# A change to a kernel

A Trainium2 kernel in raw Bass. Each change is traced through the code before it is run; then its result is given, and at the end why.

## The kernel

This version passes the check below. Parts that the changes do not touch are left out, as marked.

~~~python
from contextlib import ExitStack, contextmanager
import concourse.bass as bass
from concourse import mybir
F32 = mybir.dt.float32
BF16 = mybir.dt.bfloat16
I32 = mybir.dt.int32
U32 = mybir.dt.uint32
ALU = mybir.AluOpType
ACT = mybir.ActivationFunctionType
AX = mybir.AxisListType
IMAGES, SIDE, C = 4, 16, 192
TOKENS = SIDE * SIDE
P = 128
TILES = IMAGES * TOKENS // P
PAIR = 2
PT = PAIR * TOKENS // P
PN = PAIR * TOKENS
HEADS, HD = 12, 16
CH = C // 2
VW = HD + 1
WS = 14
WN = WS * WS
WINDOWS = 4
QSCALE = HD ** -0.5
# ... lines 25 to 29 left out
SORTED_TILES = {E: PICKS + E - 1 for E in (16, 8)}
SLOT_TILES = SORTED_TILES[16]
assert SLOT_TILES == SORTED_TILES[8] + TILES
WINDOW_BOX = [(0, 14, 0, 14), (0, 14, 14, 2), (14, 2, 0, 14), (14, 2, 14, 2)]
WINDOW_AT = [0, 196, 224, 252]
class Chain:
    def __init__(self, eng, sem):
        self.eng, self.sem, self.n = eng, sem, 0
    def free(self, ins):
        self.n += 1
        ins.then_inc(self.sem, 1)
    def wait(self):
        self.eng.wait_ge(self.sem, self.n)
# ... lines 43 to 49 left out
def stage(nc, names):
    sems = []
    def sem(name):
        sems.append(nc.alloc_semaphore(name=unique(names, name)))
        return sems[-1]
# ... lines 55 to 69 left out
    for _ in range(4):
# ... lines 71 to 98 left out
def dense(nc, out, lhs, rhs, n_rows=(CH, CH)):
    for k, rows in enumerate(n_rows):
        ins = nc.tensor.matmul(out, lhs(k, rows), rhs(k, rows), start=(k == 0), stop=(k == 1))
    return ins
BIASED = (CH, CH + 1)
def relative_setup(nc, env, w, windows):
    with stage(nc, env.names) as (block, sem):
# ... lines 106 to 108 left out
        def _(sp):
            for dst, src in w.loads:
                sp.dma_start(dst, src).then_inc(loaded, 16)
            sp.wait_ge(loaded, 16 * len(w.loads))
        @block.gpsimd
        def _(pool):
            chain = Chain(pool, filled)
# ... lines 116 to 121 stand in the diff
        if not windows:
            @block.tensor
            def _(pe):
                pe.wait_ge(loaded, 16 * len(w.loads))
                for n in range(2):
                    ins = nc.tensor.matmul(env.banks[0:CH, n, 0:TOKENS], w.rel[:, n, :], w.shrink[:, :],
                                           start=True, stop=True)
                ins.then_inc(win_made, 1)
        @block.vector
        def _(dve):
            chain = Chain(dve, steps)
            dve.wait_ge(loaded, 16 * len(w.loads))
# ... lines 134 to 150 left out
            chain.wait()
def relative_project(nc, env, w, ip, windows):
    R, xn, banks, ident = env.R, env.xn, env.banks, env.ident
    n_vjobs = 8 if windows else PT
    with stage(nc, env.names) as (block, sem):
        steps = sem("steps")
        normed, turned, xT_ready = sem("normed"), sem("turned"), sem("xT_ready")
# ... lines 158 to 163 stand in the diff
            chain(nc.vector.tensor_copy(R[:, :, :], env.X[:, bass.ds(ip * PT, PT), :]))
            if windows:
                normalise(nc, chain, env.s, xn, R, 1e-5, True)
            dve.sem_inc(normed, 1)
            if not windows:
# ... lines 169 to 172 left out
                chain.wait()
# ... lines 174 to 185 left out
                dve.sem_inc(affine_ready, 1)
            for g in range(6):
                dve.wait_ge(k_done, g + 1)
                src = banks[:, 4 + g % 4, :]
                if windows:
                    for n, (h0, nh, w0, nw) in enumerate(WINDOW_BOX):
                        real = src.rearrange("p (m a b) -> p m a b", m=PAIR, b=SIDE)[:, :, h0:h0 + nh, w0:w0 + nw]
                        dst = w.K[:, g, :, n * WN:(n + 1) * WN].rearrange("p m (a b) -> p m a b", b=WS)[:, :, 0:nh, 0:nw]
                        hot = w.hot[:, n * WN:(n + 1) * WN].rearrange("p (a b) -> p a b", b=WS)[:, None, 0:nh, 0:nw]
                        ins = nc.vector.tensor_tensor(dst, real, hot.to_broadcast([P, PAIR, nh, nw]), ALU.add)
                else:
                    for m in range(PAIR):
# ... lines 198 to 203 stand in the diff
            for c in range(2):
                act.wait_ge(turned, c + 1)
                if windows:
                    nc.scalar.activation(w.xT[0:CH, c, :], banks[0:CH, c, :], ACT.Identity,
                                         bias=w.nb[:, c:c + 1], scale=w.nw[:, c:c + 1]).then_inc(xT_ready, 1)
# ... lines 209 to 216 left out
            for a in range(2 + n_vjobs + 6):
                act.wait_ge(a_done, a + 1)
# ... lines 219 to 221 left out
                elif a < 2 + n_vjobs:
                    j = a - 2
                    if windows:
                        ins = nc.scalar.activation(w.V[0:98, 2 * j:2 * j + 2, :, 0:HD],
                                                   bank[0:98, 0:2 * C].rearrange("p (n h d) -> p n h d", n=2, d=HD), ACT.Copy)
# ... lines 227 to 240 stand in the diff
            @block.gpsimd
            def _(pool):
                chain = Chain(pool, xw_steps)
                pool.wait_ge(xT_ready, 2)
                for c in range(2):
                    for n, (h0, nh, w0, nw) in enumerate(WINDOW_BOX):
                        for m in range(PAIR):
                            src = w.xT[0:CH, c, m * TOKENS:(m + 1) * TOKENS].rearrange("p (a b) -> p a b", b=SIDE)
                            dst = w.xw[0:CH, c, m, n * WN:(n + 1) * WN].rearrange("p (a b) -> p a b", b=WS)
                            chain(nc.gpsimd.tensor_copy(dst[:, 0:nh, 0:nw], src[:, h0:h0 + nh, w0:w0 + nw]))
                pool.sem_inc(xw_ready, 1)
        @block.tensor
        def _(pe):
# ... lines 254 to 268 left out
            def values(j):
# ... lines 270 to 275 left out
                else:
                    for n in range(2):
                        m, at = divmod((2 * j + n) * 98, WINDOWS * WN)
                        ins = dense(nc, banks[0:98, a % 4, n * C:(n + 1) * C], lambda k, r: w.xw[0:r, k, m, at:at + 98],
                                    lambda k, r: w.wv[0:r, k, :], BIASED)
                ins.then_inc(a_done, 1)
# ... lines 282 to 287 stand in the diff
                for r in range(SIDE):
# ... lines 289 to 293 left out
                ins.then_inc(a_done, 1)
# ... lines 295 to 304 left out
class Layout:
# ... lines 306 to 313 stand in the diff
        return {"windows": WN, "full": TOKENS, "causal": (t + 1) * P}[self.kind]
    def chunk(self):
        return 98 if self.kind == "windows" else P
    def chunks(self, t):
        return self.width(t) // self.chunk()
    def parts(self, t):
# ... lines 320 to 331 stand in the diff
        h0, nh, w0, nw = WINDOW_BOX[window]
        if window == 0:
            h0, nh = 7 * t, 7
# ... lines 335 to 353 stand in the diff
        return self.w.V[:, m * 2 + c, h * self.w.kv_heads // HEADS, :]
def attend(nc, env, w, kind):
    R, banks, ident = env.R, env.banks, env.ident
    lay = Layout(kind, w)
    HP = HEADS // 2
    units = [(m, t, hp) for m in range(PAIR) for t in range(lay.tiles) for hp in range(HP)]
    U = len(units)
    ck = lay.chunk()
    with stage(nc, env.names) as (block, sem):
        scores_ready, max_ready, exp_ready = sem("scores_ready"), sem("max_ready"), sem("exp_ready")
        turned, copied, pv_done = sem("turned"), sem("copied"), sem("pv_done")
        normed, o_turned, OT_ready = sem("normed"), sem("o_turned"), sem("OT_ready")
        O_out, om_turned = sem("O_out"), sem("om_turned")
# ... lines 367 to 371 left out
        def S(u):
            return banks[:, u % 3, :].rearrange("p (h k) -> p h k", h=2)
        def PTb(u):
            return banks[:, 3 + u % 2, :].rearrange("p (s q) -> p s q", q=P)
        def O(tile):
            return banks[:, 5 + tile % 2, 0:3 * P].rearrange("p (g q) -> p g q", q=P)
        OM = banks[:, 7, 0:3 * P].rearrange("p (h d) -> p h d", d=32)
        @block.tensor
        def _(pe):
            for s in range(U + 9):
                if s < U:
# ... lines 383 to 397 stand in the diff
                    rows = lay.rows(t)
                    pe.wait_ge(exp_ready, u + 1)
                    if u >= 2:
                        pe.wait_ge(copied, u - 1)
                    for hh in range(2):
                        for c in range(lay.chunks(t)):
# ... lines 404 to 424 stand in the diff
                    rows = lay.rows(t)
                    pe.wait_ge(O_out, tile + 1)
# ... lines 427 to 452 left out
        def _(act):
            for s in range(U + 9):
# ... lines 455 to 465 left out
                tile = ends_tile(s - 4)
# ... lines 467 to 473 stand in the diff
                tile = ends_tile(s - 7)
                if tile is not None:
                    m, t, _ = units[s - 7]
                    act.wait_ge(o_turned, tile + 1)
                    for r0, rn, win in lay.parts(t):
                        for c in range(2):
                            src = banks[0:CH, 7, c * P + r0:c * P + r0 + rn]
# ... lines 481 to 486 left out
        def _(dve):
            chain = Chain(dve, steps)
            for s in range(U + 9):
                if s < U:
                    _, t, _ = units[s]
                    rows = lay.rows(t)
                    dve.wait_ge(scores_ready, s + 1)
# ... lines 494 to 498 left out
                if 0 <= u < U:
# ... lines 500 to 508 stand in the diff
                    rows = lay.rows(t)
# ... lines 510 to 513 left out
                    nc.vector.tensor_tensor(w.On[0:rows, tile % 2, :].rearrange("p (h d) -> p h d", d=HD),
                                            OM[0:rows, :, 0:HD],
                                            w.rsum[0:rows, tile % 2, :, None].to_broadcast([rows, HEADS, HD]),
                                            ALU.mult).then_inc(normed, 1)
                m = ends_image(s - 9)
                if m is not None:
                    dve.wait_ge(projected, m + 1)
                    r = R[:, 2 * m:2 * m + 2, :]
                    nc.vector.tensor_tensor(r, r, banks[:, 7, 0:2 * C].rearrange("p (t c) -> p t c", c=C),
                                            ALU.add).then_inc(added, 1)
            dve.wait_ge(added, PAIR)
# ... lines 525 to 529 left out
        chain(nc.vector.tensor_copy(x, env.R[:, :, :]))
# ... lines 531 to 542 stand in the diff
            chain(nc.vector.tensor_copy(R[:, :, :], env.X[:, bass.ds(ip * PT, PT), :]))
            normalise(nc, chain, env.s, xn, R, 1e-5, True)
            if base_ln:
                chain(nc.vector.tensor_copy(R[:, :, :], xn[:, :, :]))
# ... lines 547 to 615 stand in the diff
        @block.sync
        def _(sp):
            for dst, src in w.loads:
                sp.dma_start(dst, src).then_inc(loaded, 16)
            for dst, src in w.late_loads:
                sp.dma_start(dst, src).then_inc(w.late_loaded, 16)
            sp.wait_ge(loaded, 16 * len(w.loads))
        @block.gpsimd
        def _(pool):
            chain = Chain(pool, filled)
# ... lines 626 to 632 stand in the diff
    with stage(nc, env.names) as (block, sem):
# ... lines 634 to 637 left out
        def _(dve):
            chain = Chain(dve, steps)
            normalise(nc, chain, env.s, xn, R, 1e-5, not gated)
            dve.sem_inc(normed, 1)
# ... lines 642 to 690 left out
    R, xn, banks, ident, E = env.R, env.xn, env.banks, env.ident, w.experts
# ... lines 692 to 722 left out
        def _(pool):
            pool.wait_ge(normed, 1)
            nc.gpsimd.tensor_copy(w.M[:, bass.ds(ip * PT, PT), :], xn[:, :, :]).then_inc(kept, 1)
            pool.wait_ge(kept, 1)
        @block.scalar
        def _(act):
            for c in range(2):
                act.wait_ge(turned, c + 1)
                nc.scalar.activation(w.xT[0:CH, c, :], banks[0:CH, c, :],
                                     ACT.Identity if first else ACT.Copy,
                                     scale=w.nw2[:, c:c + 1] if first else 1.0).then_inc(xT_ready, 1)
            act.wait_ge(margin_ready, 1)
            nc.scalar.activation(w.margin[:, :], w.margin[:, :], ACT.Exp).then_inc(exp_done, 1)
        @block.tensor
        def _(pe):
            pe.wait_ge(normed, 1)
            turn_tiles(nc, banks, xn, ident, turned)
            pe.wait_ge(xT_ready, 2)
            for t in range(PT):
                ins = dense(nc, banks[:, 2, t * E:(t + 1) * E], lambda k, r: w.xT[0:r, k, t * P:(t + 1) * P],
                            lambda k, r: w.wr[0:r, k, :], w.r_rows)
            ins.then_inc(logits_done, 1)
def running_sum(nc, chain, bufs, n, at):
    src, dst = bufs
# ... lines 747 to 751 left out
        src, dst, s = dst, src, 2 * s
    return src
def sort_tokens(nc, env, w):
    banks, E = env.banks, w.experts
    with stage(nc, env.names) as (block, sem):
# ... lines 757 to 790 left out
        def _(pe):
            pe.wait_ge(picked, 1)
            hit = w.hit16[:, :, :].rearrange("p a e -> p (a e)")
            nc.tensor.matmul(banks[:, 0, 0:PICKS * E], env.above16[:, :], hit, start=True, stop=True)
            nc.tensor.matmul(banks[:, 1, 0:PICKS * E], env.ones16[:, :], hit, start=True, stop=True).then_inc(counted, 1)
        @block.gpsimd
        def _(pool):
            pool.wait_ge(env.slots_zeroed, 16)
            pool.wait_ge(slots_ready, 1)
            for a in range(PICKS):
                nc.gpsimd.indirect_dma_start(
# ... lines 802 to 807 stand in the diff
                sp.wait_ge(env.slots_zeroed, 16)
                dst = env.slots_in[SORTED_TILES[E] * P:, :].rearrange("(t p) c -> p t c", p=P)
                sp.dma_start(dst, w.M[:, :, :]).then_inc(shared_in, 16)
                sp.wait_ge(shared_in, 16)
# ... lines 812 to 826 left out
def experts(nc, env, w):
    banks, ident, E = env.banks, env.ident, w.experts
    NF = EF // P
    with stage(nc, env.names) as (block, sem):
# ... lines 831 to 842 left out
            def load(i, par, half):
                sp.wait_ge(x_turned, i + 1)
                sp.dma_start(w.xin[:, par, :], rows(env.slots_in, i)).then_inc(x_loaded[par], 16)
# ... lines 846 to 855 left out
        def _(pe):
# ... lines 857 to 891 left out
            pe.sem_inc(x_turned, 2)
# ... lines 893 to 899 stand in the diff
            def x_evacuate(i, par, half):
# ... lines 901 to 947 left out
        def _(pool):
            pool.wait_ge(y_stored[0], 16 * ((SLOT_TILES + 1) // 2))
            pool.wait_ge(y_stored[1], 16 * (SLOT_TILES // 2))
            for a in range(PICKS):
                nc.gpsimd.indirect_dma_start(
                    w.picked_y[:, a, :], None, env.slots_out[:, :],
                    bass.IndirectOffsetOnAxis(ap=w.slot_index[:, a:a + 1], axis=0)).then_inc(gathered[a // 4], 16)
class Env:
    pass
def build(nc, d, out):
    ctx = ExitStack()
    env = Env()
    env.names = {}
    def allocator(stack):
        def sb(name, shape, dt=F32):
            return stack.enter_context(nc.sbuf_tensor(unique(env.names, name), shape, dt))
        return sb
    with ctx:
        sb = allocator(ctx)
# ... lines 967 to 973 stand in the diff
        env.slots_in = nc.dram_tensor("slots_in", (SLOT_TILES * P, C), F32, kind="Internal").ap()
        env.slots_out = nc.dram_tensor("slots_out", (SLOT_TILES * P, C), F32, kind="Internal").ap()
        env.slots_zeroed = nc.alloc_semaphore(name="slots_zeroed")
        env.s = Scratch(sb)
        with stage(nc, env.names) as (block, sem):
            loaded, cast, cleared = sem("loaded"), sem("cast"), sem("cleared")
            @block.sync
            def _(sp):
                for dst, src in ((env.X[:], d["x"]), (env.ident[:], d["ident"]), (env.mask[:], d["mask"]),
                                 (env.iota[:], d["iota"])):
                    sp.dma_start(dst, src).then_inc(loaded, 16)
                sp.wait_ge(loaded, 64)
                sp.wait_ge(cleared, 3)
                sp.dma_start(env.slots_in.rearrange("(t p) c -> p t c", p=P),
                             env.zeros[:, None, :].to_broadcast([P, SLOT_TILES, C])).then_inc(env.slots_zeroed, 16)
            @block.vector
            def _(dve):
                nc.vector.memset(env.banks[:, :, :].rearrange("p a b -> p (a b)"), 0.0).then_inc(cleared, 1)
                nc.vector.memset(env.ones[:, :], 1.0).then_inc(cleared, 1)
                nc.vector.memset(env.zeros[:, :], 0.0).then_inc(cleared, 1)
# ... lines 994 to 1005 stand in the diff
        def loader(w, sb):
            w.loads = []
            def load(name, shape, key):
                t = sb(name, shape)
                w.loads.append((t[:], d[key]))
                return t
            return load
        for layer, windows in (("L0", True), ("L1", False)):
            with ExitStack() as stack:
                sb, w = allocator(stack), Env()
                attention_buffers(w, sb)
                load = loader(w, sb)
                w.wq, w.wk = load("wq", [CH + 1, 2, C], layer + "_wq"), load("wk", [CH + 1, 2, 6 * P], layer + "_wk")
                w.wv, w.wo = load("wv", [CH + 1, 2, C], layer + "_wv"), load("wo", [CH + 1, 2, C], layer + "_wo")
# ... lines 1020 to 1026 stand in the diff
                    w.win = load("win", [CH, 2, SIDE, 16], layer + "_win")
                    w.kpad = load("kpad", [P, 6], layer + "_kpad")
# ... lines 1029 to 1032 left out
                    w.K, w.V = sb("K", [P, 6, PAIR, WINDOWS * WN]), sb("V", [98, 8 * PAIR, HEADS, VW])
                    w.xw, w.hT = sb("xw", [CH + 1, 2, PAIR, WINDOWS * WN]), sb("hT", [P, FF // P, PN])
                else:
                    w.win = sb("win", [CH, 2, SIDE, 16])
                    w.rel, w.shrink = load("rel", [63, 2, CH], "L1_rel"), load("shrink", [63, TOKENS], "shrink")
                    w.gavg = load("gavg", [CH, CH], "gavg")
                    w.K, w.V = sb("K", [P, 6, PAIR, TOKENS]), sb("V", [P, PT, HEADS, VW])
# ... lines 1040 to 1051 left out
                            def _(dve):
                                store_residual(nc, Chain(dve, steps), env, ip, False)
        for layer in ("L2a", "L2f", "L3a"):
            experts_stack = ExitStack()
            x = expert_buffers(allocator(experts_stack), nc, d, layer) if layer != "L2a" else None
            with ExitStack() as stack:
                sb, w = allocator(stack), Env()
# ... lines 1059 to 1074 stand in the diff
                    w.w2 = load("w2", [P, FF // P, C], "L3a_w2")
                    w.hT, w.sg = sb("hT", [P, FF // P, PN]), sb("sg", [P, 2, PN])
# ... lines 1077 to 1090 left out
                            def _(dve):
                                store_residual(nc, Chain(dve, steps), env, ip, False)
# ... lines 1093 to 1102 left out
                        def _(pool):
                            chain = Chain(pool, filled)
                            chain(nc.gpsimd.memset(x.xT[CH:CH + 1, 1, :], 1.0))
                            chain(nc.gpsimd.memset(x.tile_expert[:, SORTED_TILES[x.experts]:], x.experts))
# ... lines 1107 to 1121 left out
            def _(sp):
                sp.dma_start(out, env.X[:]).then_inc(written, 16)
                sp.wait_ge(written, 16)
def expert_buffers(sb, nc, d, layer):
    x = Env()
    x.experts, name = (16, "L2f") if layer == "L2f" else (8, "L3f")
# ... lines 1128 to 1132 left out
    x.loads = [(x.wr[:], d[name + "_wr"])]
    x.nw2 = None
    if not x.shared:
# ... lines 1136 to 1145 stand in the diff
    x.logits, x.margin, x.g0, x.g1 = sb("logits", [P, PT, n]), sb("margin", [P, PT]), sb("g0", [P, PT]), sb("g1", [P, PT])
    x.top, x.topi = sb("top", [P, PT, 8]), sb("topi", [P, PT, 8], U32)
# ... lines 1148 to 1152 left out
    x.sum_a, x.sum_b, x.slots = (sb(name, [P, PICKS, n]) for name in ("sum_a", "sum_b", "slots"))
# ... lines 1154 to 1162 left out
def _chunked(np, w, b=None):
    a = np.zeros((CH + 1, 2, w.shape[1]), np.float32)
    a[0:CH] = w.reshape(2, CH, -1).transpose(1, 0, 2)
# ... lines 1166 to 1171 stand in the diff
    out = np.zeros(a.shape[:-1] + (6, 2, 4, HD), np.float32)
    out[..., 1, :] = a.reshape(a.shape[:-1] + (6, 2, HD))
# ... lines 1174 to 1182 left out
    at = (np.arange(n_out, dtype=np.float32) + np.float32(0.5)) * inv - np.float32(0.5)
# ... lines 1184 to 1186 left out
def _constants(np):
# ... lines 1188 to 1200 left out
    window = [(r, k) for r in range(WS) for k in range(WS)]
    c["L0_hot"] = _one_hot_rows(np, window * WINDOWS)
    c["L1_hot"] = _one_hot_rows(np, [(r, k) for r in range(SIDE) for k in range(SIDE)])
    at = np.arange(SIDE)[:, None] - np.arange(SIDE)[None, :] + SIDE - 1
    c["shrink"] = _shrink(np, 63, 2 * SIDE - 1)[:, at.reshape(-1)]
# ... lines 1206 to 1214 stand in the diff
    a["x"] = i["x"].reshape(-1, C)
    for layer, p, names in (("L0", "L0_conv_", ("qkv_w", "qkv_b", "proj_w", "proj_b")),
                            ("L1", "L1_conv_", ("w_qkv", "b_qkv", "w_proj", "b_proj"))):
        w, b, wo, bo = (i[p + n] for n in names)
# ... lines 1219 to 1224 left out
    at = row[:, None] - np.arange(WS)[None, :] + WS - 1
    win = np.zeros((6, HD, 2, SIDE, 16), np.float32)
# ... lines 1227 to 1230 left out
    for n in ("ln1_w", "ln1_b", "ln2_w", "ln2_b"):
        a["L0_" + n] = _columns(i["L0_conv_" + n])
# ... lines 1233 to 1248 stand in the diff
    a["L3a_w2"] = i["L3_attn_w_ffn_w2"].T.reshape(FF // P, P, C).transpose(1, 0, 2)
# ... lines 1250 to 1256 left out
def kernel(**inputs):
# ... lines 1258 to 1262 left out
    dram = {k: nc.dram_tensor("in_" + k, v.shape, F32, kind="ExternalInput").ap() for k, v in arrays.items()}
# ... lines 1264 to 1268 left out
~~~

## The check

Each version is built for the chip and then run in the instruction-level simulator with its race detector on. The run must end, and the outputs must be finite and agree with the reference within bounds. A version can fail by a data race, a semaphore race, a deadlock, NaN or inf, wrong values, a read of memory that it has not written, or a refusal by the build. The simulator fills memory that was never written with NaN and refuses most reads of bytes that still belong to an earlier tile.

## Change 1, to the kernel above

~~~diff
--- before.py
+++ after.py
@@ -116,6 +116,8 @@
             chain(nc.gpsimd.memset(w.V[:, :, :, HD:VW], 1.0))
             chain(nc.gpsimd.memset(w.xT[CH:CH + 1, 1, :], 1.0))
             chain(nc.gpsimd.memset(w.OT[CH:CH + 1, 1, :], 1.0))
+            chain(nc.gpsimd.memset(w.Q[64:P, 0::2, :], 0.0))
+            chain(nc.gpsimd.memset(w.Q[0:64, 1::2, :], 0.0))
             if windows:
                 chain(nc.gpsimd.memset(w.xw[0:CH, :, :, :], 0.0))
                 chain(nc.gpsimd.memset(w.xw[CH:CH + 1, 1, :, :], 1.0))
@@ -158,6 +160,17 @@
         stats_ready, group_ready, affine_ready = sem("stats_ready"), sem("group_ready"), sem("affine_ready")
         xw_ready, xw_steps = sem("xw_ready"), sem("xw_steps")
         a_done, a_out, k_done, k_out = sem("a_done"), sem("a_out"), sem("k_done"), sem("k_out")
+        odd_out = sem("odd_out")
+        def queries_out(copy, g, half):
+            rows = slice(64 * half, 64 * half + 64)
+            bank, q = banks[rows, (2 + n_vjobs + g) % 4, :], w.Q[rows, 2 * g + half, :]
+            if not windows:
+                return copy(q, bank)
+            for n, (h0, nh, w0, nw) in enumerate(WINDOW_BOX):
+                src = bank.rearrange("p (m a b) -> p m a b", m=PAIR, b=SIDE)[:, :, h0:h0 + nh, w0:w0 + nw]
+                dst = q.rearrange("p (m t) -> p m t", m=PAIR)[:, :, WINDOW_AT[n]:WINDOW_AT[n] + nh * nw]
+                ins = copy(dst.rearrange("p m (a b) -> p m a b", b=nw), src)
+            return ins
         @block.vector
         def _(dve):
             chain = Chain(dve, steps)
@@ -198,6 +211,10 @@
                         ins = nc.vector.tensor_tensor(w.K[:, g, m, :], src[:, m * TOKENS:(m + 1) * TOKENS],
                                                       w.hot[:, :], ALU.add)
                 ins.then_inc(k_out, 1)
+            for g in range(6):
+                dve.wait_ge(a_done, 2 + n_vjobs + g + 1)
+                queries_out(nc.vector.tensor_copy, g, 1).then_inc(odd_out, 1)
+            dve.wait_ge(odd_out, 6)
             dve.wait_ge(k_out, 6)
         @block.scalar
         def _(act):
@@ -227,14 +244,8 @@
                     else:
                         ins = nc.scalar.activation(w.V[:, j, :, 0:HD], bank[:, 0:C].rearrange("p (h d) -> p h d", d=HD),
                                                    ACT.Copy)
-                elif windows:
-                    for n, (h0, nh, w0, nw) in enumerate(WINDOW_BOX):
-                        src = bank.rearrange("p (m a b) -> p m a b", m=PAIR, b=SIDE)[:, :, h0:h0 + nh, w0:w0 + nw]
-                        dst = w.Q[:, a - 2 - n_vjobs, :].rearrange("p (m t) -> p m t", m=PAIR)
-                        dst = dst[:, :, WINDOW_AT[n]:WINDOW_AT[n] + nh * nw].rearrange("p m (a b) -> p m a b", b=nw)
-                        ins = nc.scalar.activation(dst, src, ACT.Copy)
                 else:
-                    ins = nc.scalar.activation(w.Q[:, a - 2 - n_vjobs, :], bank, ACT.Copy)
+                    ins = queries_out(nc.scalar.copy, a - 2 - n_vjobs, 0)
                 ins.then_inc(a_out, 1)
             act.wait_ge(a_out, 2 + n_vjobs + 6)
         if windows:
@@ -282,6 +293,8 @@
             def relative(g):
                 a = 2 + n_vjobs + g
                 pe.wait_ge(a_out, a - 3)
+                if g >= 4:
+                    pe.wait_ge(odd_out, g - 3)
                 row, c = 32 * (g % 3), g // 3
                 q = w.qT[row:row + 32, c, :].rearrange("p (m a b) -> p m a b", m=PAIR, b=SIDE)
                 o = banks[:, a % 4, :].rearrange("p (m a b) -> p m a b", m=PAIR, b=SIDE)
@@ -306,8 +319,8 @@
     def __init__(self, kind, w):
         self.kind, self.w = kind, w
         self.tiles = 3 if kind == "windows" else 2
-        self.slots = 3 if kind == "causal" else 2
-        self.slot_rows = 32 if kind == "causal" else 64
+        self.rows_in = CH if kind == "causal" else P
+        self.group = 6 if kind == "causal" else 2
     def rows(self, t):
         return P if self.kind != "windows" else (98, 98, 68)[t]
     def width(self, t):
@@ -320,12 +333,6 @@
         if self.kind != "windows":
             return [(0, P, 0)]
         return [(0, 98, 0)] if t < 2 else [(32 * (n - 1), WINDOW_BOX[n][1] * WINDOW_BOX[n][3], n) for n in (1, 2, 3)]
-    def heads(self, hp):
-        h = hp % self.slots + 2 * self.slots * (hp // self.slots)
-        return h, h + self.slots
-    def rows_of(self, h):
-        r0 = self.slot_rows * (h % self.slots)
-        return slice(r0, r0 + (HD if self.kind == "causal" else self.slot_rows)), h // self.slots
     def tokens(self, ap, m, t, window):
         if self.kind != "windows":
             return ap[:, m * TOKENS + t * P:m * TOKENS + (t + 1) * P]
@@ -335,19 +342,18 @@
         a = ap[:, m * TOKENS:(m + 1) * TOKENS].rearrange("p (a b) -> p a b", b=SIDE)
         return a[:, h0:h0 + nh, w0:w0 + nw]
     def q(self, m, t, h, window):
-        rows, g = self.rows_of(h)
-        q = self.w.Q[rows, g, :]
+        q = self.w.Q[0:self.rows_in, h, :]
         if self.kind != "windows":
             return self.tokens(q, m, t, window)
         at = m * TOKENS + (98 * t if window == 0 else WINDOW_AT[window])
         return q[:, at:at + (98 if window == 0 else WINDOW_BOX[window][1] * WINDOW_BOX[window][3])]
     def k(self, m, t, h, window):
-        rows, g = self.rows_of(h)
+        g = h // self.group
         if self.kind == "causal":
-            return self.w.K[rows, g, m * TOKENS:m * TOKENS + self.width(t)]
+            return self.w.K[:, g, m * TOKENS:m * TOKENS + self.width(t)]
         if self.kind == "full":
-            return self.w.K[rows, g, m, :]
-        return self.w.K[rows, g, m, window * WN:(window + 1) * WN]
+            return self.w.K[:, g, m, :]
+        return self.w.K[:, g, m, window * WN:(window + 1) * WN]
     def v(self, m, h, c, window):
         if self.kind == "windows":
             return self.w.V[0:98, m * 8 + window * 2 + c, h, :]
@@ -383,15 +389,35 @@
                     m, t, hp = units[s]
                     if s >= 3:
                         pe.wait_ge(exp_ready, s - 2)
-                    for hh, h in enumerate(lay.heads(hp)):
+                    for hh in range(2):
+                        h = 2 * hp + hh
                         for r0, rn, win in lay.parts(t):
                             ins = nc.tensor.matmul(S(s)[r0:r0 + rn, hh, 0:lay.width(t)], lay.q(m, t, h, win),
-                                                   lay.k(m, t, h, win), start=True, stop=(kind != "causal"),
+                                                   lay.k(m, t, h, win), start=(hh == 0 or kind != "causal"),
+                                                   stop=(kind != "causal"),
                                                    skip_group_check=(kind == "causal"))
-                        if kind == "causal":
-                            ins = nc.tensor.matmul(S(s)[:, hh, t * P:(t + 1) * P], env.ident16[:, :], env.mask16[:, :],
-                                                   start=False, stop=True, skip_group_check=True)
-                    ins.then_inc(scores_ready, 1)
+                    if kind != "causal":
+                        ins.then_inc(scores_ready, 1)
+                u = s - 3
+                if 0 <= u < U and u % 2 == 1:
+                    m, t, hp = units[u]
+                    tile = u // HP
+                    pe.wait_ge(copied, u + 1)
+                    if hp == 1 and tile >= 2:
+                        pe.wait_ge(O_out, tile - 1)
+                    for r0, rn, win in lay.parts(t):
+                        for c in range(lay.chunks(t)):
+                            for j in range(4):
+                                h = 2 * hp - 2 + j
+                                ins = nc.tensor.matmul(O(tile)[32 * j:32 * j + VW, h // 4, r0:r0 + rn],
+                                                       lay.v(m, h, c, win),
+                                                       w.PT[0:ck, (u - 1 + j // 2) % 4, j % 2 * lay.chunks(t) + c, r0:r0 + rn],
+                                                       start=(c == 0), stop=(c == lay.chunks(t) - 1))
+                    ins.then_inc(pv_done, 1)
+                if s < U and kind == "causal":
+                    t = units[s][1]
+                    nc.tensor.matmul(S(s)[:, :, t * P:(t + 1) * P], env.ident16[:, :], env.mask16[:, :, :],
+                                     start=False, stop=True, skip_group_check=True).then_inc(scores_ready, 1)
                 u = s - 2
                 if 0 <= u < U:
                     m, t, hp = units[u]
@@ -404,21 +430,6 @@
                             ins = nc.tensor.transpose(PTb(u)[0:ck, hh * lay.chunks(t) + c, 0:rows],
                                                       w.Pr[0:rows, u % 3, hh, c * ck:(c + 1) * ck], ident[0:rows, 0:rows])
                     ins.then_inc(turned, 1)
-                u = s - 3
-                if 0 <= u < U:
-                    m, t, hp = units[u]
-                    tile = u // HP
-                    pe.wait_ge(copied, u + 1)
-                    if hp == 0 and tile >= 2:
-                        pe.wait_ge(O_out, tile - 1)
-                    for hh, h in enumerate(lay.heads(hp)):
-                        for r0, rn, win in lay.parts(t):
-                            for c in range(lay.chunks(t)):
-                                ins = nc.tensor.matmul(O(tile)[32 * (h % 4):32 * (h % 4) + VW, h // 4, r0:r0 + rn],
-                                                       lay.v(m, h, c, win),
-                                                       w.PT[0:ck, u % 2, hh * lay.chunks(t) + c, r0:r0 + rn],
-                                                       start=(c == 0), stop=(c == lay.chunks(t) - 1))
-                    ins.then_inc(pv_done, 1)
                 tile = ends_tile(s - 5)
                 if tile is not None:
                     m, t, _ = units[s - 5]
@@ -467,7 +478,7 @@
                 if tile is not None:
                     _, t, _ = units[s - 4]
                     rows = lay.rows(t)
-                    act.wait_ge(pv_done, s - 4 + 1)
+                    act.wait_ge(pv_done, (s - 4 + 1) // 2)
                     if tile >= 2:
                         act.wait_ge(om_turned, tile - 1)
                     nc.scalar.activation(w.Os[:, tile % 2, :, 0:rows], O(tile)[:, :, 0:rows], ACT.Copy).then_inc(O_out, 1)
@@ -500,9 +511,9 @@
                     _, t, _ = units[u]
                     rows, n = lay.rows(t), 2 * lay.chunks(t)
                     dve.wait_ge(turned, u + 1)
-                    if u >= 2:
-                        dve.wait_ge(pv_done, u - 1)
-                    nc.vector.tensor_copy(w.PT[0:ck, u % 2, 0:n, 0:rows], PTb(u)[0:ck, 0:n, 0:rows]).then_inc(copied, 1)
+                    if u >= 4:
+                        dve.wait_ge(pv_done, u // 2 - 1)
+                    nc.vector.tensor_copy(w.PT[0:ck, u % 4, 0:n, 0:rows], PTb(u)[0:ck, 0:n, 0:rows]).then_inc(copied, 1)
                 tile = ends_tile(s - 6)
                 if tile is not None:
                     _, t, _ = units[s - 6]
@@ -531,12 +542,17 @@
 def causal_project(nc, env, w, ip, base_ln, inner_rms, rope):
     R, xn, banks, ident = env.R, env.xn, env.banks, env.ident
     NKV = w.kv_heads
-    NQK = HEADS + NKV
+    products = [(n, c, sw) for n in range(2) for c in range(2) for sw in range(2 if rope else 1)]
+    per = 2 if rope else 1
+    act_heads = [(c, j) for c in range(2) for j in range(6) if (j >= 3 if rope else c == 0)]
+    dve_heads = [(c, j) for c in range(2) for j in range(6) if (c, j) not in act_heads]
     with stage(nc, env.names) as (block, sem):
         steps = sem("steps")
         normed, turned, xT_ready = sem("normed"), sem("turned"), sem("xT_ready")
-        qk_done, v_done, v_out = sem("qk_done"), sem("v_done"), sem("v_out")
-        spread, qk_turned, qk_out = sem("spread"), sem("qk_turned"), sem("qk_out")
+        product_done, v_done, v_out = sem("product_done"), sem("v_done"), sem("v_out")
+        rotated, Q_out, bank_read = sem("rotated"), sem("Q_out"), sem("bank_read")
+        def bank(i):
+            return banks[0:CH, 2 + i % 6, :]
         @block.vector
         def _(dve):
             chain = Chain(dve, steps)
@@ -547,69 +563,64 @@
             if inner_rms is not None:
                 normalise(nc, chain, env.s, xn, R, inner_rms, False)
             dve.sem_inc(normed, 1)
-            for t in range(PT):
-                dve.wait_ge(qk_done, t + 1)
-                ps = banks[:, t, 0:NQK * HD].rearrange("p (h d) -> p h d", d=HD)
-                if t >= 2:
-                    dve.wait_ge(qk_turned, t - 1)
-                qs, ks = w.spread[:, t % 2, 0], w.spread[:, t % 2, 1]
-                if rope:
-                    cos = w.cos[:, t % 2, None, :].to_broadcast([P, NQK, HD])
-                    sin = w.sin[:, t % 2, None, :].to_broadcast([P, NQK, HD])
-                    chain.free(nc.vector.tensor_tensor(w.ra[:, :, :], ps, cos, ALU.mult))
-                    chain.free(nc.vector.tensor_tensor(w.rb[:, :, 0::2], ps[:, :, 1::2], sin[:, :, 0::2], ALU.mult))
-                    chain.free(nc.vector.tensor_tensor(w.rb[:, :, 1::2], ps[:, :, 0::2], sin[:, :, 1::2], ALU.mult))
+            if rope:
+                halves = lambda ap: ap.rearrange("p (m q) -> p m q", m=PAIR)
+                for i in range(0, len(products), 2):
+                    n, c, _ = products[i]
+                    dve.wait_ge(product_done, i + 2)
+                    cos = w.cos[:, None, :].to_broadcast([CH, PAIR, TOKENS])
+                    sin = w.sin[:, None, :].to_broadcast([CH, PAIR, TOKENS])
+                    dst = w.qT[:, c, :] if n == 0 else w.K[:, c, :]
+                    chain.free(nc.vector.tensor_tensor(halves(dst), halves(bank(i)), cos, ALU.mult))
+                    chain.free(nc.vector.tensor_tensor(halves(w.rb[:, :]), halves(bank(i + 1)), sin, ALU.mult))
                     chain.wait()
-                    chain.free(nc.vector.tensor_tensor(qs[:, :, 0:HD], w.ra[:, 0:HEADS, :], w.rb[:, 0:HEADS, :], ALU.add))
-                    if NKV == HEADS:
-                        chain.free(nc.vector.tensor_tensor(ks[:, :, 0:HD], w.ra[:, HEADS:, :], w.rb[:, HEADS:, :], ALU.add))
-                    else:
-                        rep = HEADS // NKV
-                        for j in range(rep):
-                            chain.free(nc.vector.tensor_tensor(ks[:, j::rep, 0:HD], w.ra[:, HEADS:, :], w.rb[:, HEADS:, :],
-                                                               ALU.add))
-                else:
-                    chain.free(nc.vector.tensor_copy(qs[:, :, 0:HD], ps[:, 0:HEADS, :]))
-                    chain.free(nc.vector.tensor_copy(ks[:, :, 0:HD], ps[:, HEADS:, :]))
-                chain.wait()
-                dve.sem_inc(spread, 1)
+                    dve.sem_inc(bank_read, 2)
+                    chain(nc.vector.tensor_tensor(dst, dst, w.rb[:, :], ALU.add))
+                    dve.sem_inc(rotated, 1)
+            for c, j in dve_heads:
+                if not rope:
+                    dve.wait_ge(product_done, c + 1)
+                src = w.qT[:, c, :] if rope else bank(c)
+                chain.free(nc.vector.tensor_scalar(w.Q[:, 6 * c + j, :], src, w.own[:, j:j + 1], None, ALU.mult))
+            chain.wait()
         @block.scalar
         def _(act):
             for c in range(2):
                 act.wait_ge(turned, c + 1)
                 nc.scalar.activation(w.xT[0:CH, c, :], banks[0:CH, c, :], ACT.Copy if w.nw is None else ACT.Identity,
                                      scale=1.0 if w.nw is None else w.nw[:, c:c + 1]).then_inc(xT_ready, 1)
-            for t in range(PT):
-                act.wait_ge(v_done, t + 1)
-                nc.scalar.activation(w.V[:, t, :, 0:HD],
-                                     banks[:, 4 + t, 0:NKV * HD].rearrange("p (h d) -> p h d", d=HD), ACT.Copy).then_inc(v_out, 1)
-            for t in range(PT):
-                act.wait_ge(qk_turned, t + 1)
-                nc.scalar.activation(w.Q[:, :, t * P:(t + 1) * P], banks[0:CH, t, :].rearrange("p (g q) -> p g q", g=4),
-                                     ACT.Copy, scale=QSCALE)
-                nc.scalar.activation(w.K[:, :, t * P:(t + 1) * P], banks[0:CH, 4 + t, :].rearrange("p (g q) -> p g q", g=4),
-                                     ACT.Copy).then_inc(qk_out, 1)
-            act.wait_ge(qk_out, PT)
+            for c, j in act_heads:
+                act.wait_ge(rotated if rope else product_done, c + 1)
+                src = w.qT[:, c, :] if rope else bank(c)
+                nc.scalar.activation(w.Q[:, 6 * c + j, :], src, ACT.Identity,
+                                     scale=w.own[:, j:j + 1]).then_inc(Q_out, 1)
+            if not rope:
+                for c in range(2):
+                    act.wait_ge(product_done, 2 + c + 1)
+                    nc.scalar.activation(w.K[:, c, :], bank(2 + c), ACT.Copy).then_inc(Q_out, 1)
+            for b in range(2):
+                act.wait_ge(v_done, b + 1)
+                nc.scalar.activation(w.V[:, 2 * b:2 * b + 2, :, 0:HD].rearrange("p t h d -> p (t h) d"),
+                                     banks[:, b, 0:2 * NKV * HD].rearrange("p (t h d) -> p (t h) d", t=2, d=HD),
+                                     ACT.Copy).then_inc(v_out, 1)
+            act.wait_ge(v_out, 2)
+            act.wait_ge(Q_out, 6 if rope else 8)
         @block.tensor
         def _(pe):
             pe.wait_ge(normed, 1)
             turn_tiles(nc, banks, xn, ident, turned)
             pe.wait_ge(xT_ready, 2)
+            for i, (n, c, sw) in enumerate(products):
+                if i >= 6:
+                    pe.wait_ge(bank_read, i - 5)
+                at = ((n * per + sw) * 2 + c) * CH
+                dense(nc, bank(i), lambda k, r: w.wqk[0:r, k, at:at + CH], lambda k, r: w.xT[0:r, k, :],
+                      w.in_rows).then_inc(product_done, 1)
             for t in range(PT):
-                x = lambda k, r: w.xT[0:r, k, t * P:(t + 1) * P]
-                dense(nc, banks[:, t, 0:NQK * HD], x, lambda k, r: w.wqkv[0:r, k, 0:NQK * HD],
-                      w.in_rows).then_inc(qk_done, 1)
-                dense(nc, banks[:, 4 + t, 0:NKV * HD], x, lambda k, r: w.wqkv[0:r, k, NQK * HD:],
-                      w.in_rows).then_inc(v_done, 1)
-            for t in range(PT):
-                pe.wait_ge(spread, t + 1)
-                pe.wait_ge(v_out, t + 1)
-                for g in range(4):
-                    for n in range(2):
-                        ins = nc.tensor.transpose(banks[0:CH, 4 * n + t, g * P:(g + 1) * P],
-                                                  w.spread[:, t % 2, n, 3 * g:3 * g + 3, :].rearrange("p h d -> p (h d)"),
-                                                  ident[:, :])
-                ins.then_inc(qk_turned, 1)
+                ins = dense(nc, banks[:, t // 2, t % 2 * NKV * HD:(t % 2 + 1) * NKV * HD],
+                            lambda k, r: w.xT[0:r, k, t * P:(t + 1) * P], lambda k, r: w.wv[0:r, k, :], w.in_rows)
+                if t % 2 == 1:
+                    ins.then_inc(v_done, 1)
 def causal_setup(nc, env, w):
     with stage(nc, env.names) as (block, sem):
         loaded, filled = sem("loaded"), sem("filled")
@@ -626,7 +637,6 @@
             chain(nc.gpsimd.memset(w.V[:, :, :, HD:VW], 1.0))
             chain(nc.gpsimd.memset(w.xT[CH:CH + 1, 1, :], 1.0))
             chain(nc.gpsimd.memset(w.OT[CH:CH + 1, 1, :], 1.0))
-            chain(nc.gpsimd.memset(w.spread[:, :, :, :, HD:], 0.0))
 def feed_forward(nc, env, w, ip, gated):
     R, xn, banks, ident = env.R, env.xn, env.banks, env.ident
     NF = FF // P
@@ -802,6 +812,11 @@
                     env.slots_in[:, :], bass.IndirectOffsetOnAxis(ap=w.slot_index[:, a:a + 1], axis=0),
                     w.M[:, a // 2, :], None).then_inc(scattered, 16)
             pool.wait_ge(scattered, 16 * PICKS)
+        if w.last_loads:
+            @block.sync
+            def _(sp):
+                for dst, src in w.last_loads:
+                    sp.dma_start(dst, src).then_inc(w.experts_loaded, 16)
         if w.shared:
             @block.sync
             def _(sp):
@@ -893,7 +908,7 @@
             pe.sem_inc(gu_done, 2)
             pe.sem_inc(h_turned, 2)
             pe.sem_inc(down_done, 2)
-            pe.wait_ge(w.experts_loaded, 16 * len(w.expert_loads))
+            pe.wait_ge(w.experts_loaded, 16 * (len(w.expert_loads) + len(w.last_loads)))
             pipeline(pe, SLOT_TILES, ((turn, 0), (up, 1), (turn_hidden, 2), (down, 3)))
         @block.scalar
         def _(act):
@@ -967,7 +982,7 @@
         env.banks = ctx.enter_context(nc.psum_tensor("banks", [P, 8, BANK], F32))
         env.X, env.R, env.xn = sb("X", [P, TILES, C]), sb("R", [P, PT, C]), sb("xn", [P, PT, C])
         env.ident, env.mask = sb("ident", [P, P]), sb("mask", [P, P])
-        env.ident16, env.mask16 = sb("ident16", [P, P], BF16), sb("mask16", [P, P], BF16)
+        env.ident16, env.mask16 = sb("ident16", [P, P], BF16), sb("mask16", [P, 2, P], BF16)
         env.ones, env.iota = sb("ones", [1, P]), sb("iota", [P, SLOT_TILES + 1])
         env.above16, env.ones16 = sb("above16", [P, P], BF16), sb("ones16", [P, P], BF16)
         env.zeros = sb("zeros", [P, C])
@@ -994,12 +1009,12 @@
                 nc.vector.memset(env.ones16[:, :], 1.0).then_inc(cleared, 1)
                 dve.wait_ge(loaded, 64)
                 nc.vector.tensor_copy(env.ident16[:, :], env.ident[:, :]).then_inc(cast, 1)
-                nc.vector.tensor_copy(env.mask16[:, :], env.mask[:, :]).then_inc(cast, 1)
+                nc.vector.tensor_copy(env.mask16[:, :, :], env.mask[:, None, :].to_broadcast([P, 2, P])).then_inc(cast, 1)
                 nc.vector.tensor_scalar(env.above16[:, :], env.mask[:, :], 0.0, None, ALU.is_lt).then_inc(cast, 1)
                 dve.wait_ge(cast, 3)
                 dve.wait_ge(cleared, 4)
         def attention_buffers(w, sb):
-            w.Pr, w.PT = sb("Pr", [P, 3, 2, TOKENS]), sb("PT", [P, 2, 4, P])
+            w.Pr, w.PT = sb("Pr", [P, 3, 2, TOKENS]), sb("PT", [P, 4, 4, P])
             w.nmax, w.rsum = sb("nmax", [P, 4, 2]), sb("rsum", [P, 2, HEADS])
             w.Os = sb("Os", [P, 2, 3, P])
             w.On, w.OT, w.xT = sb("On", [P, 2, C]), sb("OT", [CH + 1, 2, PN]), sb("xT", [CH + 1, 2, PN])
@@ -1020,7 +1035,7 @@
                 w.hot = load("hot", [P, WINDOWS * WN if windows else TOKENS], layer + "_hot")
                 w.qslot, w.odd = load("qslot", [CH, 2, HD], "qslot"), load("odd", [CH, 2], "odd")
                 w.bd, w.qT = sb("bd", [CH, 2, SIDE, 2, 32]), sb("qT", [CH, 2, PN])
-                w.Q = sb("Q", [P, 6, PN])
+                w.Q = sb("Q", [P, HEADS, PN])
                 w.in_rows = w.out_rows = BIASED
                 w.kv_heads = HEADS
                 if windows:
@@ -1059,16 +1074,21 @@
                 attention_buffers(w, sb)
                 load = loader(w, sb)
                 w.kv_heads = 3 if layer == "L2f" else HEADS
-                nqkv = (HEADS + 2 * w.kv_heads) * HD
-                w.wqkv, w.wo = load("wqkv", [CH + 1, 2, nqkv], layer + "_wqkv"), load("wo", [CH + 1, 2, C], layer + "_wo")
+                w.wqk = load("wqk", [CH + 1, 2, 2 * C if layer == "L2a" else 4 * C], layer + "_wqk")
+                w.wv = load("wv", [CH + 1, 2, w.kv_heads * HD], layer + "_wv")
+                w.wo, w.own = load("wo", [CH + 1, 2, C], layer + "_wo"), load("own", [CH, 6], "own")
                 w.in_rows = w.out_rows = BIASED if layer == "L2a" else (CH, CH)
-                w.Q, w.K = sb("Q", [CH, 4, PN]), sb("K", [CH, 4, PN])
-                w.V, w.spread = sb("V", [P, PT, w.kv_heads, VW]), sb("spread", [P, 2, 2, HEADS, 32])
+                if layer == "L2f":
+                    w.Q = x.gu[:, x.experts - 4:, :, :].rearrange("p e k f -> p (e k f)").rearrange("p (h n) -> p h n", h=HEADS)
+                else:
+                    w.Q = sb("Q", [CH, HEADS, PN])
+                w.K = sb("K", [CH, 2, PN])
+                w.V = sb("V", [P, PT, w.kv_heads, VW])
                 w.nw, w.late_loads = None, []
                 if layer != "L2a":
                     w.nw = load("nw", [CH, 2], layer + "_norm1")
-                    w.cos, w.sin = load("cos", [P, 2, HD], "cos"), load("sin", [P, 2, HD], "sin")
-                    w.ra, w.rb = (sb(n, [P, HEADS + w.kv_heads, HD]) for n in ("ra", "rb"))
+                    w.cos, w.sin = load("cos", [CH, TOKENS], "cos"), load("sin", [CH, TOKENS], "sin")
+                    w.qT, w.rb = sb("qT", [CH, 2, PN]), sb("rb", [CH, PN])
                 if layer == "L3a":
                     w.fnw = load("fnw", [CH, 2], "L3a_norm2")
                     w.w1, w.w3 = load("w1", [CH + 1, 2, FF], "L3a_w1"), load("w3", [CH + 1, 2, FF], "L3a_w3")
@@ -1136,10 +1156,12 @@
         x.nw2 = sb("nw2", [CH, 2])
         x.loads.append((x.nw2[:], d["L2f_norm2"]))
     x.gu, x.dn = sb("gu", [CH, x.stored, 2, 2 * EF]), sb("dn", [P, x.stored, EF // P, C])
-    x.expert_loads = []
+    x.expert_loads, x.last_loads = [], []
     for e in range(0, x.stored, 4):
+        loads = x.last_loads if n == 16 and e == n - 4 else x.expert_loads
         e = slice(e, min(e + 4, x.stored))
-        x.expert_loads += [(x.gu[:, e], d[name + "_gu"][:, e]), (x.dn[:, e], d[name + "_dn"][:, e])]
+        loads.append((x.gu[:, e], d[name + "_gu"][:, e]))
+        x.expert_loads.append((x.dn[:, e], d[name + "_dn"][:, e]))
     x.experts_loaded = nc.alloc_semaphore(name=name + "_experts_loaded")
     x.M = sb("M", [P, TILES, C])
     x.expert, x.weight = sb("expert", [P, TILES, 2]), sb("weight", [P, TILES, 2])
@@ -1166,6 +1188,8 @@
     if b is not None:
         a[CH, 1] = b
     return a
+def _swapped(w):
+    return w.reshape(w.shape[0], -1, 2)[:, :, ::-1].reshape(w.shape)
 def _columns(v):
     return v.reshape(2, CH).T
 def _padded_keys(np, a):
@@ -1206,9 +1230,9 @@
     inv = (1.0 / 10000.0 ** (np.arange(0, HD, 2, dtype=np.float32) / HD)).astype(np.float32)
     ang = np.arange(TOKENS, dtype=np.float32)[:, None] * inv[None, :]
     cos, sin = np.cos(ang), np.sin(ang)
-    cos = np.stack([cos, cos], -1).reshape(2, P, HD).transpose(1, 0, 2)
-    sin = np.stack([-sin, sin], -1).reshape(2, P, HD).transpose(1, 0, 2)
-    c["cos"], c["sin"] = cos.astype(np.float32), sin.astype(np.float32)
+    cos, sin = np.stack([cos, cos], -1).reshape(TOKENS, HD), np.stack([-sin, sin], -1).reshape(TOKENS, HD)
+    c["cos"], c["sin"] = (np.tile(a.T, (CH // HD, 1)).astype(np.float32) for a in (cos, sin))
+    c["own"] = np.kron(np.eye(CH // HD), np.full((HD, 1), QSCALE)).astype(np.float32)
     return c
 def _lay_out(np, i):
     a = _constants(np)
@@ -1233,16 +1257,22 @@
     a["L0_w1"] = _chunked(np, i["L0_conv_fc1_w"], i["L0_conv_fc1_b"])
     a["L0_w2"] = i["L0_conv_fc2_w"].reshape(FF // P, P, C).transpose(1, 0, 2)
     a["L0_b2"] = i["L0_conv_fc2_b"].reshape(1, C)
-    a["L2a_wqkv"] = _chunked(np, np.concatenate([i["L2_attn_w" + n].T for n in "qkv"], 1),
-                             np.concatenate([i["L2_attn_b" + n] for n in "qkv"]))
+    a["L2a_wqk"] = _chunked(np, np.concatenate([i["L2_attn_w" + n].T for n in "qk"], 1),
+                            np.concatenate([i["L2_attn_b" + n] for n in "qk"]))
+    a["L2a_wv"] = _chunked(np, i["L2_attn_wv"].T, i["L2_attn_bv"])
     a["L2a_wo"] = _chunked(np, i["L2_attn_wo"].T, i["L2_attn_bo"])
-    a["L2f_wqkv"] = _chunked(np, i["L2_ffn_w_qkv"])
+    q, k, v = np.split(i["L2_ffn_w_qkv"], [C, C + 3 * HD], 1)
+    k = np.repeat(k.reshape(C, 3, HD), HEADS // 3, 1).reshape(C, C)
+    a["L2f_wqk"] = _chunked(np, np.concatenate([q, _swapped(q), k, _swapped(k)], 1))
+    a["L2f_wv"] = _chunked(np, v)
     a["L2f_wo"] = _chunked(np, i["L2_ffn_w_out"])
     a["L2f_norm1"], a["L2f_norm2"] = _columns(i["L2_ffn_norm1_w"]), _columns(i["L2_ffn_norm2_w"])
     a["L2f_wr"] = _chunked(np, i["L2_ffn_w_router"])
     a["L2f_gu"] = i["L2_ffn_w_gate_up"].reshape(16, 2, CH, 2 * EF).transpose(2, 0, 1, 3)
     a["L2f_dn"] = i["L2_ffn_w_down"].reshape(16, EF // P, P, C).transpose(2, 0, 1, 3)
-    a["L3a_wqkv"] = _chunked(np, np.concatenate([i["L3_attn_w_" + n].T for n in "qkv"], 1))
+    q, k, v = (i["L3_attn_w_" + n].T for n in "qkv")
+    a["L3a_wqk"] = _chunked(np, np.concatenate([q, _swapped(q), k, _swapped(k)], 1))
+    a["L3a_wv"] = _chunked(np, v)
     a["L3a_wo"] = _chunked(np, i["L3_attn_w_o"].T)
     a["L3a_norm1"], a["L3a_norm2"] = _columns(i["L3_attn_w_ln1"]), _columns(i["L3_attn_w_ln2"])
     a["L3a_w1"], a["L3a_w3"] = _chunked(np, i["L3_attn_w_ffn_w1"].T), _chunked(np, i["L3_attn_w_ffn_w3"].T)
~~~

### Trace

1. Hunks in order.
- `relative_setup`: two Pool memsets zero the unused halves of `w.Q`.
- `relative_project`: new `odd_out` and `queries_out`; DVE copies rows 64..127, ACT rows 0..63; PE waits on `odd_out`.
- `Layout`: `heads` and `rows_of` removed; `q` and `k` span `rows_in` partitions.
- `attend`: new `start` flag on scores; PV once per two units; one mask matmul; `pv_done` counts halved; `PT` has 4 slots.
- `causal_project`: rewritten with `bank(i)`, `product_done`, `rotated`, `Q_out`, `bank_read`, `w.own`.
- `causal_setup`: `spread` memset removed.
- `sort_tokens`, `experts`: `last_loads` on `experts_loaded`.
- `build`: `mask16` [P,2,P], `PT` [P,4,4,P], `Q` [P,12,PN]; the L2f `Q` aliases `x.gu[:, 12:]`.
- Host layouts: `wqk`, `wv`, `cos`, `sin`, `own`.

2. Zero fill. Head `2*g+half` is written on rows `64*half..64*half+63`. The memsets cover rows 64..127 of even heads and rows 0..63 of odd heads, the exact complement. WINDOW_AT ranges 196+28+28+4 fill all 256 columns per image, so `q` reads only written bytes.

3. `relative_project` banks. `n_vjobs` is 8 or 4, so g=0..5 use banks 2,3,0,1,2,3 in both layers.
- Does g=4 overwrite bank 2 under the DVE read of g=0? `pe.wait_ge(odd_out, g - 3)` gives 1 for g=4 and 2 for g=5, closing both.
- ACT and DVE read one bank at partitions 0..63 and 64..127. The Trainium skill, PSUM — Partial Sum Buffer, states that different quadrants of one bank may be accessed together.
- Can DVE and PE block each other? DVE does six K jobs before the queries. PE needs `odd_out` 1 at `relative(4)`, so all `k_done` increments must come earlier on PE. That PE order is in left-out lines 295 to 304.

4. Causal scores. hh=0 has `start=True` and clears the bits of bank `s % 3` on all four quadrants. hh=1 has `start=False`, writes columns 256 onward with clear bits, and overwrites. The mask matmul then adds at columns `t*P` and `256+t*P`, where both heads set bits (width is `(t+1)*P`). PV matmuls between them go to banks 5 and 6 only. Both heads get score plus mask.

5. PV pairing. For odd u, hp is 1, 3, 5, so h covers 0..3, 4..7, 8..11 with `h // 4` = 0, 1, 2 and `h % 4` = j. Slot `(u-1+j//2) % 4` picks unit u-1 for j=0,1 and unit u for j=2,3. Each j is a separate quadrant, so the four `start` flags do not clear each other.
- DVE writes slot `u % 4`, last read by the pair holding u-4. u=4 waits `pv_done` 1 (pair 0,1); u=5 waits 1; u=6 and u=7 wait 2; u=35 waits 16 (pair 30,31). Each count is exact.
- ACT at tile end u=5 waits 6//2=3, the last pair of tile 0; u=11 waits 6.
- `hp == 1` is the first write to `O(tile)`, so the `O_out` wait moved with it.
- PV at s=u+3 waits `copied` u+1, whose transpose was issued at s-1. No cycle forms.

6. `causal_project` with rope. Products 0..7 use banks 2..7, then 2, 3.
- `at = ((n*2+sw)*2+c)*CH` matches the q, swapped q, k, swapped k layout of 768 columns.
- i=6 waits `bank_read` 1 and i=7 waits 2. One `sem_inc(bank_read, 2)` after `chain.wait()` takes it from 0 to 2, covering both reads. The value 1 is never held, though only that increment can meet the wait.
- `w.rb` is rewritten only after `chain(...)` on the add, assuming the call in left-out lines 43 to 49 waits.
- ACT reads `qT[:, c]` after `rotated` c+1, and pairs 0 and 1 are q with c=0, 1.
- V goes to banks 0 and 1 after `xT_ready` 2, and ACT reads them after `v_done`.

7. `causal_project` without rope (L2a). Products 0..3 are q0, q1, k0, k1 in banks 2..5. `act_heads` is c=0 (bank 2) and `dve_heads` c=1 (bank 3, `product_done` 2). ACT later reads banks 4 and 5, so no bank is shared. `Q_out` totals 6+2=8, and 6 with rope. `own` is [96,6] with QSCALE on the head's 16 rows, and head `6c+j` pairs with `K[:, h // 6]`.

8. The L2f alias. Four experts times 2 times `2*EF` floats must split into 12 heads. The value of EF is left out. Scores of `gu` shaped `reshape(16, 2, CH, 2 * EF)` give 16*EF floats, so a head is 16*EF/12 wide.
- `w.Q[:, 6*c+j, :]` is the output of an op whose source is [96, 512], so 16*EF must be 6144, that is EF = 384. `NF = EF // P` permits 128, 256 or 384; only 384 fits.
- The `gu` load for experts 12..15 moves to `sort_tokens`, after attention. The stage end in left-out lines orders it behind the Q reads.

9. The new SP block in `sort_tokens`. `last_loads` is filled when `n == 16`, and `x.nw2` is loaded from `L2f_norm2` when `not x.shared`. So L2f is unshared, and only one `@block.sync` exists per call. `experts` waits for 16 times the combined count, which is 8 DMAs for L2f as before. The first reader of the bytes is behind that wait.

10. Space. `Q` in L0 and L1 grows from 12288 to 24576 bytes per partition and `PT` from 4096 to 8192. L3a adds 8192 to `Q`, 4096 `qT`, and keeps `wqk`+`wv` at 7680 against 4608, beside the expert buffers. The total cannot be formed from the printed lines.

11. Operands. The DVE multiplies by `cos` and `sin` take one PSUM input and one SBUF input at partition 0. In `queries_out` source and destination both start at 64. `queries_out` returns the last instruction, which carries `a_out`. The mask output is a strided [128,2,128] pattern inside one bank. The V copy merges `(t h)`, valid because `V` is [P, PT, kv_heads, VW].

12. Neighbours on one engine. DVE writes `Q` heads with `chain.free`, to disjoint bytes. The removed `spread` and `qk_turned` waits go with the `spread` buffer, no longer used, and the `qk_out` wait is replaced by the one on `Q_out`. K rows now contracted against zero Q must be finite, and both halves were read before by the other head.

13. No printed line gives a certain fault. The riskiest new access is `relative(4)` rewriting bank 2 under the DVE copy, closed by `pe.wait_ge(odd_out, g - 3)`. Residual risks, in order: a cycle if K jobs follow `relative(4)` on PE, a space refusal, and the jump of `bank_read` past 1. The forecast is a pass.

Verdict before the run: it passes the check (chance of passing: 60 in 100).

### Result

The version passed the check.

## Why change 1 passed

A near version failed with a data race:

~~~text
PsumBankConflict: PSUM bank conflict (core 0): DVE READ(banks) and the earlier Activation READ(banks) both use PSUM bank 2, partitions 0-31, and nothing orders them: the earlier instruction is Activation instruction #441 and engine DVE is only synchronized with Activation instructions through #438.
Prior Instruction I-3785 : ACT Activation out=[dt.float32@Q_3_set+2560:[[6144, 96], [1, 512]]] in=[dt.float32@banks_set+1024:[[4096, 96], [1, 512]], 0, dt.float32@own_set+5:[[6, 96], [1, 1]], 0] func=ActivationFunctionType.Identity  update:S[Q_out]++1
[cut]
~~~

From that version to this one (the hunks that bear on the fault; one other is left out):

~~~diff
--- before.py
+++ after.py
@@ -544,4 +545,6 @@
     products = [(n, c, sw) for n in range(2) for c in range(2) for sw in range(2 if rope else 1)]
     per = 2 if rope else 1
+    act_heads = [(c, j) for c in range(2) for j in range(6) if (j >= 3 if rope else c == 0)]
+    dve_heads = [(c, j) for c in range(2) for j in range(6) if (c, j) not in act_heads]
     with stage(nc, env.names) as (block, sem):
         steps = sem("steps")
@@ -575,13 +578,9 @@
                     chain(nc.vector.tensor_tensor(dst, dst, w.rb[:, :], ALU.add))
                     dve.sem_inc(rotated, 1)
-            else:
-                for c in range(2):
-                    dve.wait_ge(product_done, 2 + c + 1)
-                    chain.free(nc.vector.tensor_copy(w.K[:, c, :], bank(2 + c)))
-            for c in range(2):
-                dve.wait_ge(rotated if rope else product_done, c + 1)
+            for c, j in dve_heads:
+                if not rope:
+                    dve.wait_ge(product_done, c + 1)
                 src = w.qT[:, c, :] if rope else bank(c)
-                for j in range(3):
-                    chain.free(nc.vector.tensor_scalar(w.Q[:, 6 * c + j, :], src, w.own[:, j:j + 1], None, ALU.mult))
+                chain.free(nc.vector.tensor_scalar(w.Q[:, 6 * c + j, :], src, w.own[:, j:j + 1], None, ALU.mult))
             chain.wait()
         @block.scalar
@@ -591,10 +590,13 @@
                 nc.scalar.activation(w.xT[0:CH, c, :], banks[0:CH, c, :], ACT.Copy if w.nw is None else ACT.Identity,
                                      scale=1.0 if w.nw is None else w.nw[:, c:c + 1]).then_inc(xT_ready, 1)
-            for c in range(2):
+            for c, j in act_heads:
                 act.wait_ge(rotated if rope else product_done, c + 1)
                 src = w.qT[:, c, :] if rope else bank(c)
-                for j in range(3, 6):
-                    nc.scalar.activation(w.Q[:, 6 * c + j, :], src, ACT.Identity,
-                                         scale=w.own[:, j:j + 1]).then_inc(Q_out, 1)
+                nc.scalar.activation(w.Q[:, 6 * c + j, :], src, ACT.Identity,
+                                     scale=w.own[:, j:j + 1]).then_inc(Q_out, 1)
+            if not rope:
+                for c in range(2):
+                    act.wait_ge(product_done, 2 + c + 1)
+                    nc.scalar.activation(w.K[:, c, :], bank(2 + c), ACT.Copy).then_inc(Q_out, 1)
             for b in range(2):
                 act.wait_ge(v_done, b + 1)
@@ -603,5 +605,5 @@
                                      ACT.Copy).then_inc(v_out, 1)
             act.wait_ge(v_out, 2)
-            act.wait_ge(Q_out, 6)
+            act.wait_ge(Q_out, 6 if rope else 8)
         @block.tensor
         def _(pe):
~~~

The tightest place is `causal_project` without rope, where both engines read the query products straight from PSUM: `src = w.qT[:, c, :] if rope else bank(c)`. The Trainium skill, PSUM — Partial Sum Buffer, states that two engines on one bank and quadrant collide, reads against reads included; the message applies the same rule.

The near version split each bank by head: DVE took `range(3)` and ACT `range(3, 6)` of the same `bank(c)`, each waiting only on `product_done`. For c=0 that is bank 2. The message's ACT instruction I-3785 reads `banks_set+1024` (2 times 512) with scale `own_set+5`, so j=5, and writes `Q_3_set+2560` (5 times 512). The DVE reader is cut off; in the printed lines the only DVE read of bank 2 without rope is the `tensor_scalar` with c=0.

The line `act_heads = [... if (j >= 3 if rope else c == 0)]` keeps it right. Without rope, ACT takes all of c=0 (bank 2) and `dve_heads` all of c=1 (bank 3); the K copies from banks 4 and 5 move to ACT, so `Q_out` reaches 6+2=8. With rope the split by j stays, because `src` is `w.qT` in SBUF. Behaviour on a chip: not run.

The trace in hindsight. The forecast was right. Step 7 decided it, placing ACT on banks 2, 4, 5 and DVE on bank 3; step 13 ranked `relative(4)` as riskier instead.

Step 10 has one false number: "L3a adds 8192 to `Q`" should be 16384 bytes (4×512×4 = 8192 to 12×512×4 = 24576). Its "7680 against 4608" holds: `wqkv` took 576×2×4 = 4608. Step 8's list of values for EF is too short, since `NF = EF // P` sets no upper limit; that only 384 fits still follows from 16*EF = 6144. Step 11's "both start at 64" holds only for `half` 1; for `half` 0 both start at 0.

Step 3 (PE order), step 6 (`chain` waits) and step 8 (EF, stage end) rested on left-out lines; step 9 inferred `x.shared`. The pass settles the space doubt at the build and, for the simulator, the PE cycle and the `bank_read` jump.

To carry over. When evacuation of matmul results is split between ScalarE and VectorE, list bank and quadrant for every read in each branch of a flag such as `rope`. An unordered split by head over the same partitions of one PSUM bank collides even though both engines only read.
